# A change to a kernel

A Trainium2 kernel in raw Bass. Each change is traced through the code before it is run; then its result is given, and at the end why.

## The inputs

From the reference program:

~~~python
kernel_name = 'mk_conv_attn_hybrid_d2_conv_nchw128_6d66e5'
~~~

The reference program's inputs, by name, type and shape:

~~~text
x: float32 [8, 128, 56, 56]
L0_conv_offset_w: float32 [18, 128, 3, 3]
L0_conv_offset_b: float32 [18]
L0_conv_conv_w: float32 [128, 128, 3, 3]
L1_attn_Wq: float32 [128, 128]
L1_attn_Wk: float32 [128, 128]
L1_attn_Wv: float32 [128, 128]
L1_ffn_gate_w: float32 [64, 128]
L1_ffn_gate_b: float32 [64]
L1_ffn_weight1: float32 [64, 129, 512]
L1_ffn_weight2: float32 [64, 513, 128]
~~~

## The kernel

This version passes the check below. Parts that the changes do not touch are left out, as marked.

~~~python
from contextlib import ExitStack
import numpy as np
import concourse.bass as bass
from concourse import mybir
F32 = mybir.dt.float32
I32 = mybir.dt.int32
U32 = mybir.dt.uint32
ALU = mybir.AluOpType
ACT = mybir.ActivationFunctionType
AXX = mybir.AxisListType.X
P = 128
B, C, H, W = 8, 128, 56, 56
N = H * W
TILES = -(-N // P)
NP = TILES * P
LAST = N - (TILES - 1) * P
ALL = B * TILES
HP = H + 2
TAPS = 9
E = 64
TOP = 8
# ... lines 22 to 24 left out
CHUNK = 512
PER = CHUNK // P
# ... lines 27 to 33 left out
XW = 64
BLOCK = 2 * XW
PLANE = HP * BLOCK
RING = 5
# ... lines 38 to 42 left out
SLOTS = 32
T1_GROUPS = 4
LAG_S, LAG_V, LAG_T = 6, 7, 8
EXPERTS, WSLOTS = 4, 4
WHALF = EXPERTS * HID
NEG = -3.0e38
# ... lines 49 to 54 stand in the diff
    (1, "E", "vals", -1, 6), (1, "M", "query", -1, 6),
    (2, "L", "turn_xf", -1, 4),
    (3, "E", "logit", -1, 4), (3, "F", "gstat", 1, 0),
    (4, "L", "keys", 0, 0),
    (5, "E", "vals", 0, 0), (5, "M", "chunk", 1, 0), (5, "L", "query", 0, 0),
# ... lines 60 to 80 left out
SHARES = [(k, min(2 * CHUNK, N - k)) for k in range(0, N, 2 * CHUNK)]
# ... lines 82 to 91 left out
def misc_order():
    order = [("gstat", 0, 0)]
# ... lines 94 to 97 left out
    for step in range(END):
# ... lines 99 to 106 left out
    return sum((u[0] in MISC_BY_DVE) == mine for u in MISC_ORDER[:MISC_AT[use] + 1])
MISC_COUNT = {u: misc_count(u) for u in MISC_ORDER}
def chunks_of(i):
    total = (i + 1) * P
    return [(k, min(CHUNK, total - k)) for k in range(0, total, CHUNK)]
def chunks_in(t):
    return len(chunks_of(t % TILES)) if 0 <= t < ALL else 0
# ... lines 114 to 119 stand in the diff
    return [(b + 1, n)] if b + 1 < B and 0 <= n < ROW_GROUPS else []
def inner_rounds(step):
    return range(1, max(chunks_in(step - LAG_V), chunks_in(step - LAG_S) - 2, 2))
def ring_order():
    order = [("gstat", 0, 0)]
    for what, n in FIRST_ORDER:
# ... lines 126 to 131 stand in the diff
        order += misc_at(step, "E")
        order += [("rows", *k) for k in rows_of(step)]
# ... lines 134 to 144 stand in the diff
RING_AT = {u: k for k, u in enumerate(RING_ORDER)}
assert len(RING_AT) == len(RING_ORDER)
def slot(b, i):
    return ((GPI * b + i // PER) * PER + i % PER) % SLOTS
# ... lines 149 to 164 left out
        self.after, self.sem, self.n = after, sem, 0
# ... lines 166 to 169 left out
def hybrid_kernel(nc, x_cm, x_tok, off_w, off_b, conv_w, wq, wk, wv, gate_w, gate_b, w1, w2,
# ... lines 171 to 176 left out
    with ExitStack() as ctx:
# ... lines 178 to 182 left out
        ident = ctx.enter_context(nc.sbuf_tensor("ident", [P, P], F32))
# ... lines 184 to 193 left out
    r, at = k % WSLOTS, slice(k * EXPERTS, (k + 1) * EXPERTS)
# ... lines 195 to 200 left out
def first_part(nc, x_cm, x_tok, off_w, off_b, conv_w, wq, wk, wv, gate_w, gate_b, w1, w2, base, b1_t, b2, pooled, ident, shared, w_in,
               c_base, c_ident, c_mask, c_group, c_sel, pair_table, t2_dram, pm_dram, rz_dram):
    with ExitStack() as ctx:
        def sb(name, shape, dt=F32):
            return ctx.enter_context(nc.sbuf_tensor(name, shape, dt))
        def psum(name):
            return ctx.enter_context(nc.psum_tensor(name, [P, 512], F32))
# ... lines 208 to 213 stand in the diff
        offw_t = sb("offw_t", [P, TAPS, OFF_COLS])
        sel = sb("sel", [P, 18])
# ... lines 216 to 218 left out
        gate_t = sb("gate_t", [P, E])
        xpad = shared[:, 0:HP * XW]
# ... lines 221 to 230 stand in the diff
        g_cols = TAPS * 2 * C
        g = [shared[:, 2 * WHALF + r * g_cols:2 * WHALF + (r + 1) * g_cols].rearrange("p (n c) -> p n c", n=TAPS)
# ... lines 233 to 235 left out
        t1 = sb("t1", [P, T1_GROUPS * PER, C])
        bn_a, mv_a = sb("bn_a", [P, 6]), sb("mv_a", [P, T1_GROUPS * PER, 2])
# ... lines 238 to 259 stand in the diff
        pm_tok = middle[:, 0:TILES * E].rearrange("p (t e) -> p t e", e=E)
        qf, qi, tmp, fx1, eq, om, a = (
# ... lines 262 to 267 left out
        first_image = keys[:, 0:N]
        zero = prob[0:XW, 0:C]
# ... lines 270 to 276 stand in the diff
        x_in = sem("x_in")
# ... lines 278 to 283 left out
        stats_done, affine_done, normalised, indexed = (
            sem("stats_done"), sem("affine_done"), sem("normalised"), sem("indexed"))
        indexed_early = sem("indexed_early")
        rows_tp, rows_ev = sem("rows_tp"), sem("rows_ev")
# ... lines 288 to 293 stand in the diff
        replaced, lexp_done, rz_done, chosen = sem("replaced"), sem("lexp_done"), sem("rz_done"), sem("chosen")
        dve_link = sem("dve_link")
        def filled(after, use):
# ... lines 297 to 305 stand in the diff
            at = slot(b, k0 // P) * P
            return keys[:, at:at + w]
        block = ctx.enter_context(nc.Block())
        @block.sync
        def _(sp):
# ... lines 311 to 320 left out
            for dst, src in ((ident[:], c_ident), (raw_off, off_w.rearrange("o c a k -> o (c a k)")),
                             (group[:], c_group)):
                sp.dma_start(dst, src).then_inc(const_in, 16)
# ... lines 324 to 331 stand in the diff
            for r in range(2):
                for y, j in ((0, 0), (HP - 2, 1), (HP - 1, 0), (HP - 1, 1)):
                    sp.dma_start(cells[r][y * XW:(y + 1) * XW, j], zero).then_inc(border_in, 16)
            def load_tokens(k):
# ... lines 336 to 341 left out
                at, row = k % T1_GROUPS * PER, b * N + gr * CHUNK
# ... lines 343 to 345 left out
                else:
                    sp.dma_start(t1[0:LAST, at, :], x_tok[row:row + LAST]).then_inc(xt_in[k % T1_GROUPS], 16)
# ... lines 348 to 353 left out
            for step in range(END):
                b, s = image_of(step)
                t = step - LAG_T
                if 0 <= t < ALL:
                    tb, i = image_of(t)
# ... lines 359 to 375 left out
                if 0 <= b - 1 < B:
                    if s == LCHOSEN[-1] + 1:
# ... lines 378 to 380 left out
                        sp.dma_start(rz_dram[b - 1], rz[:]).then_inc(rz_out, 16)
# ... lines 382 to 402 left out
        def _(pool):
            after = Waits(pool)
            pool.memset(xpad[:], 0.0).then_inc(zeroed, 1)
            pool.memset(prob[:, 0:C], 0.0).then_inc(zeroed, 1)
            pool.memset(offw_t[:], 0.0).then_inc(zeroed, 1)
# ... lines 408 to 413 stand in the diff
                if t < TURN:
                    after(indexed_early, 1)
                else:
                    after(indexed, b + 1)
# ... lines 418 to 426 left out
        def _(act):
            after = Waits(act)
            def normalise(k, part):
# ... lines 430 to 432 left out
                given = first_image.rearrange("p (y x) -> p y x", x=W)[:, y0:y1, :] if k == 0 else inner
                act.activation(inner, given, ACT.Identity, bias=nb[:, 0:1], scale=rs[:, 0:1]).then_inc(normalised, 1)
            def scale_first(t, p):
# ... lines 436 to 441 left out
                for n in range(3 * p, 3 * p + 3):
                    first = g[t % RING][:, n, 0:C]
                    last = act.activation(first, first, ACT.Copy, scale=wa[:, b % 2, i * TAPS + n:i * TAPS + n + 1])
                last.then_inc(scaled, 1)
            def keep_samples(t, p):
                after(smp_tp, PIECES * t + p + 1)
                act.activation(smp_t[p][:], ring_bank(("smp", t, p))[:, 0:3 * P], ACT.Copy).then_inc(smp_ev, 1)
            def keep_rows(k, n):
# ... lines 450 to 452 left out
                act.activation(rows_out[at % 2][:], ring_bank(("rows", k, n))[:].rearrange("p (i c) -> p i c", c=C),
                               ACT.Copy).then_inc(rows_ev, 1)
            def keep_prob(t, c):
                w = chunks_of(t % TILES)[c][1]
                q = CHUNKS_BEFORE[t] + c
# ... lines 458 to 463 stand in the diff
                    return
                filled(after, use)
                if what == "chunk":
                    last = act.activation(offs[:, n % 2 * OFF_W:(n % 2 + 1) * OFF_W], ring_bank(use)[:, 0:OFF_W], ACT.Copy)
                elif what == "keys":
                    w = group_size(n) * P
                    after(scored, CHUNKS_BEFORE[max(b if n else b - 1, 0) * TILES])
# ... lines 471 to 477 stand in the diff
                    if k >= 2:
                        pb, pg = divmod(k - 2, GPI)
                        after(scored, CHUNKS_BEFORE[pb * TILES + pg * PER + group_size(pg)])
                    last = act.activation(qt[k % 2][:, 0:w], ring_bank(use)[:, 0:w], ACT.Copy)
                elif what == "turn_xf":
                    w = group_size(n) * P
                    last = act.activation(xf_t[:, 0:w], ring_bank(use)[:, 0:w], ACT.Copy)
                elif what == "logit":
                    w = min(CHUNK, N - n * CHUNK)
                    after(pm_out, 16 * b)
                    last = act.activation(logit[:, n * CHUNK:n * CHUNK + w], ring_bank(use)[0:E, 0:w], ACT.Identity,
                                          bias=gate_bias[:, 0:1])
# ... lines 490 to 500 left out
            act.activation(offw_t[:, :, 0:18], bank_r[3][:, 0:TAPS * 18].rearrange("p (t k) -> p t k", k=18),
                           ACT.Copy).then_inc(setup_ev, 1)
            for part in range(PARTS):
                normalise(0, part)
            for what, n in FIRST_ORDER:
                if what == "rows":
                    keep_rows(0, n)
                elif what == "setup":
                    after(setup_mm, 2)
                    for r in range(2):
                        act.activation(convw_t[:, 4 * r:4 * r + 4, :], ring_bank(("setup", 0, r))[:].rearrange("p (t o) -> p t o", o=P),
                                       ACT.Copy).then_inc(setup_ev, 1)
                    act.activation(convw_t[:, 8, :], ring_bank(("setup", 0, 2))[:, 0:P], ACT.Copy).then_inc(setup_ev, 1)
                    act.activation(wv_t[:], ring_bank(("setup", 0, 2))[:, P:2 * P], ACT.Copy).then_inc(setup_ev, 1)
                    act.activation(wqk[:], ring_bank(("setup", 0, 2))[:, 2 * P:3 * P], ACT.Copy, scale=SCALE).then_inc(setup_ev, 1)
                    act.activation(gate_t[:], ring_bank(("setup", 0, 2))[:, 3 * P:3 * P + E], ACT.Copy).then_inc(setup_ev, 1)
# ... lines 517 to 520 left out
            for step in range(END):
                b, s = image_of(step)
                v = step - LAG_V
                samples_first = step < ALL and chunks_in(step - LAG_S) == 1
                if samples_first:
                    for p in range(PIECES):
                        keep_samples(step, p)
# ... lines 528 to 540 stand in the diff
                    keep_rows(k, n)
                for use in misc_at(step, "F"):
                    keep_misc(use)
                if 0 <= b - 1 < B:
                    for k, (at, w) in enumerate(SHARES):
                        if s == LEXP[k]:
                            after(replaced, b)
# ... lines 548 to 565 stand in the diff
                    if early and pieces:
                        scale_first(step + 1, pieces.pop(0))
                    if c >= 2 and parts:
                        normalise(b + 1, parts.pop(0))
# ... lines 570 to 576 left out
        def _(dve):
            after = Waits(dve)
            link = Link(after, dve_link)
# ... lines 580 to 652 left out
            def index_rows(k, tiles):
# ... lines 654 to 657 left out
                dve.scalar_tensor_tensor(table_of(idx, k, tiles), qy, float(BLOCK), d, ALU.mult, ALU.add)\
                   .then_inc(indexed_early if tiles == EARLY_TILES else indexed, 1)
# ... lines 660 to 665 left out
            def add_second(t, p):
# ... lines 667 to 670 left out
                for n in range(3 * p, 3 * p + 3):
                    first = g[t % RING][:, n, 0:C]
                    last = dve.scalar_tensor_tensor(first, g[t % RING][:, n, C:],
                                                    wb[:, b % 2, i * TAPS + n:i * TAPS + n + 1], first,
                                                    ALU.mult, ALU.add)
                last.then_inc(sampled, 1)
            def keep_scores(t, c):
# ... lines 678 to 686 stand in the diff
                    return
                filled(after, use)
                if what == "gstat":
                    last = dve.tensor_copy(gstat[:, 0:2], ring_bank(use)[:, 0:2])
                elif what == "turn":
# ... lines 692 to 711 left out
            for p in range(PIECES):
                add_second(0, p)
# ... lines 714 to 725 stand in the diff
                    after(t2_done, t + 1)
                    link(dve.bn_stats(bn_b[:], t2[k % 2][:, j, :]))
                    dve.bn_aggr(mv_b[:, k % 2 * PER + j, :], bn_b[:]).then_inc(stats_b, 1)
                for c in range(min(chunks_in(ts), 3)):
                    keep_scores(ts, c)
                n = step - 1
                if 0 <= n < ALL and (n % TILES % PER == PER - 1 or n % TILES == TILES - 1):
                    nb_, i = image_of(n)
# ... lines 734 to 743 stand in the diff
                    m, k = i % PER + 1, GPI * tb + i // PER
                    at, first = k % 2 * PER, slot(tb, i - m + 1)
                    after(stats_b, t + 1)
                    if tb >= 1 and i >= PER:
                        filled(after, ("pooled", tb - 1, 0))
                    elif tb >= 2:
                        filled(after, ("pooled", tb - 2, 0))
                    y = rsqrt(mv_b[:, at:at + m, 1], m)
                    for j in range(m):
                        dve.tensor_scalar(xf[:, first + j, :], t2[k % 2][:, j, :], mv_b[:, at + j, 0:1], y[:, j:j + 1],
# ... lines 754 to 759 stand in the diff
                    after(xt_in[k % T1_GROUPS], 16 * (k // T1_GROUPS + 1))
                    dve.tensor_tensor(row, ring_bank(("conv", step, 0))[:, 0:P], row, ALU.add).then_inc(t1_done, 1)
# ... lines 762 to 780 stand in the diff
                    if s == STATS_A:
# ... lines 782 to 800 left out
                if 0 <= b - 1 < B:
                    if s == LREPLACE:
                        link(dve.max(top[:], best[:].rearrange("e n k -> e (n k)")))
                        dve.tensor_scalar(lmax[:], top[:, 0:1], -1.0, None, ALU.mult)
                        dve.match_replace(rest, top[:], logit[:, 0:N], NEG).then_inc(replaced, 1)
# ... lines 806 to 810 left out
                    if s == LCHOSEN[-1]:
                        after(rz_out, 16 * (b - 1))
                        link(dve.tensor_reduce(rz[:], zsum[:], AXX, ALU.add))
                        dve.reciprocal(rz[:], rz[:]).then_inc(rz_done, 1)
        @block.tensor
        def _(pe):
            after = Waits(pe)
            def free_ring(use):
                k = RING_AT[use]
                if k >= BANKS:
                    what, t, n = RING_ORDER[k - BANKS]
                    if what == "smp":
                        after(smp_ev, PIECES * t + n + 1)
                    elif what == "rows":
# ... lines 825 to 830 stand in the diff
                        after(setup_ev, (2, 3, 7)[n])
                    elif what != "prob":
                        emptied(after, (what, t, n))
                    else:
                        after(prob_ev, CHUNKS_BEFORE[t] + n + 1)
# ... lines 836 to 842 left out
            def fill_misc(use):
                what, b, n = use
                free_ring(use)
                bank = ring_bank(use)
# ... lines 847 to 849 left out
                elif what == "chunk":
                    after(normalised, PARTS * b + min(8 * n + 8, H - 1) * PARTS // H + 1)
                    rows = xpad[:].rearrange("p (y x) -> p y x", x=XW)
# ... lines 853 to 857 left out
                elif what == "turn":
                    emptied(after, ("chunk", b, min(2 * n + 1, OFF_CHUNKS - 1)))
                    for k in range(min(TURN, TILES - TURN * n)):
                        last = pe.matmul(bank[:, k * 18:(k + 1) * 18], offs[:, k * P:(k + 1) * P], sel[:],
                                         start=True, stop=True)
                elif what == "keys":
# ... lines 864 to 870 stand in the diff
                        last = pe.matmul(bank[:, k * P:(k + 1) * P], key_chunk(b, n * CHUNK + k * P, P), wv_t[:],
                                         start=True, stop=True)
                elif what == "query":
                    w = group_size(n) * P
                    last = pe.matmul(bank[:, 0:w], wqk[:], key_chunk(b, n * CHUNK, w), start=True, stop=True)
# ... lines 876 to 894 left out
                elif what == "turn_pooled":
                    emptied(after, ("pooled", b, 0))
                    last = pe.transpose(bank[:, 0:E], pooled_rows, ident[0:E, 0:E])
                last.then_inc(misc_mm, 1)
            after(const_in, 16 * 3)
            for n in range(TAPS):
                last = pe.transpose(bank_r[3][:, n * 18:(n + 1) * 18],
# ... lines 902 to 908 stand in the diff
                    turn_rows(0, k)
                elif what == "setup":
                    after(weights_in, 16 * 10)
                    first = [ring_bank(("setup", 0, r)) for r in range(3)]
                    for r in range(3):
                        free_ring(("setup", 0, r))
# ... lines 915 to 923 stand in the diff
                    fill_misc((what, 0, k))
            after(setup_ev, 7)
            for step in range(END):
                ts, v = step - LAG_S, step - LAG_V
                b, i = image_of(step)
                def turn_samples(p):
                    use = ("smp", step, p)
                    bank = ring_bank(use)
# ... lines 932 to 945 left out
                def scores(c):
                    tb, ti = image_of(ts)
                    k0, w = chunks_of(ti)[c]
# ... lines 949 to 954 stand in the diff
                    use = ("prob", v, c)
                    k0, w = chunks_of(v % TILES)[c]
                    after(exp_done, v + 1)
                    free_ring(use)
# ... lines 959 to 964 stand in the diff
                    q = CHUNKS_BEFORE[v] + c
                    after(prob_ev, q + 1)
                    if c == 0:
                        emptied(after, ("vals", tb, ti // PER))
# ... lines 969 to 978 stand in the diff
                for c in range(min(chunks_in(ts), 3)):
# ... lines 980 to 984 left out
                if step < ALL:
                    products(0)
# ... lines 987 to 1001 stand in the diff
                    if c - 1 < chunks_in(v):
                        attend(c - 1)
                    if c == 1:
                        for use in misc_at(step, "M"):
# ... lines 1006 to 1011 stand in the diff
    G = EXPERTS
# ... lines 1013 to 1016 left out
    PAIRS = B // 2
    CH = [(k, min(CHUNK, N - k)) for k in range(0, N, CHUNK)]
# ... lines 1019 to 1025 left out
    with ExitStack() as ctx:
        def sb(name, shape):
            return ctx.enter_context(nc.sbuf_tensor(name, shape, F32))
        def psum(name):
            return ctx.enter_context(nc.psum_tensor(name, [P, 512], F32))
        def sem(name):
            return ctx.enter_context(nc.semaphore(name))
# ... lines 1033 to 1036 left out
        rz = sb("rz_all", [P, PAIRS])
# ... lines 1038 to 1052 left out
        turned, biased = sem("turned"), sem("biased")
# ... lines 1054 to 1101 left out
        def _(act):
            act.wait_ge(padded, 1)
            act.wait_ge(padded_d, 1)
            act.activation(pooled_t[:, :, 0:B].rearrange("p e b -> p b e"), pooled[:], ACT.Copy).then_inc(pooled_ev, 1)
# ... lines 1106 to 1116 left out
            def keep_turned(units):
                for n in units:
                    if n % 2:
                        b, j = divmod(n, UNITS)
                        k0, w = CH[j]
                        act.wait_ge(res_tp, n + 1)
                        act.activation(res[:, b, k0:k0 + w], bank_q[1][:, 0:w], ACT.Copy).then_inc(res_a, 1)
            for k in range(ROUNDS + 3):
                if k < ROUNDS:
                    act.wait_ge(first_mm, k + 1)
                    if k >= 2:
                        act.wait_ge(turned, k - 1)
                    act.activation(hsb[k % 2][:], bank_h[k % 2][:], ACT.Copy).then_inc(first_ev, 1)
# ... lines 1130 to 1147 left out
        def _(dve):
            dve.memset(pooled_t[:, E // 2:, :], 0.0).then_inc(padded_d, 1)
            def keep_turned(units):
                for n in units:
                    if n % 2 == 0:
                        b, j = divmod(n, UNITS)
                        k0, w = CH[j]
                        dve.wait_ge(res_tp, n + 1)
                        dve.tensor_copy(res[:, b, k0:k0 + w], bank_q[0][:, 0:w]).then_inc(res_d, 1)
            for k in range(ROUNDS + 2):
                keep_turned(part_of_round(k, 0))
                t, y = k - 1, k - 2
                if 0 <= t < ROUNDS:
                    dve.wait_ge(turned, t + 1)
                    if t >= 2:
                        dve.wait_ge(gelued, t - 1)
                    bias = b1_t[:, t * G:(t + 1) * G, :].rearrange("p e j -> p j e")
# ... lines 1165 to 1185 left out
            for n in range(B * UNITS):
                q, h = divmod(n, 2)
                p, j = divmod(q, UNITS)
                k0, w = CH[j]
                piece = res[:, 2 * p + h, k0:k0 + w]
                dve.wait_ge(spreaded, n + 1)
                dve.tensor_tensor(piece, bank_r[n % 8][:, 0:w], piece, ALU.add).then_inc(added, 1)
        @block.tensor
        def _(pe):
            pe.wait_ge(pooled_ev, 1)
            def first(k):
# ... lines 1197 to 1203 left out
            def turn(k):
# ... lines 1205 to 1210 left out
                last.then_inc(turned, 1)
# ... lines 1212 to 1221 left out
            def turn_tokens(units):
                for n in units:
                    b, j = divmod(n, UNITS)
                    piece = 2 * b + (j >= HALF)
                    k0, w = CH[j]
# ... lines 1227 to 1247 left out
            for n in range(B * UNITS):
                q, h = divmod(n, 2)
                p, j = divmod(q, UNITS)
                k0, w = CH[j]
# ... lines 1252 to 1261 left out
def shape_constants():
    pixel = np.arange(TILES * P).reshape(TILES, P).T
    inside = pixel < N
    y = np.where(inside, pixel // W + 1, 1)
    x = np.where(inside, pixel % W + 1, 1)
# ... lines 1267 to 1273 stand in the diff
            ((of[:, None] == of[None, :]) * (GROUPS / C * XW / W)).astype(np.float32), sel]
def kernel(**inputs):
# ... lines 1276 to 1279 left out
    given = [x.reshape(B, C, N), np.ascontiguousarray(x.transpose(0, 2, 3, 1)).reshape(B * N, C)]
    given += [np.ascontiguousarray(inputs[n]) for n in _WEIGHTS] + shape_constants()
    arrays, args = {}, []
    for i, a in enumerate(given):
        arrays[f"in_{i}_dram"] = a
        args.append(nc.dram_tensor(f"in_{i}_dram", a.shape, mybir.dt.from_np(a.dtype), kind="ExternalInput").ap())
    args.append(nc.dram_tensor("out_dram", (B, C, N), F32, kind="ExternalOutput").ap())
# ... lines 1287 to 1289 left out
~~~

## The check

Each version is built for the chip and then run in the instruction-level simulator with its race detector on. The run must end, and the outputs must be finite and agree with the reference within bounds. A version can fail by a data race, a semaphore race, a deadlock, NaN or inf, wrong values, a read of memory that it has not written, or a refusal by the build. The simulator fills memory that was never written with NaN and refuses most reads of bytes that still belong to an earlier tile. The race detector takes semaphore waits and drains, with what follows from them, as order. Queue order serves between TensorE's matmuls and transposes, except in the row-tile case below; on another engine it does not order a compute instruction's write after an earlier compute instruction's read, whatever the distance. It also counts as data races, when nothing orders them, two engines on one PSUM bank and 32-partition quadrant, reads included; two matmuls from different row tiles of one tiling mode into one bank and quadrant; and two Pool instructions in which different Q7 cores both read or both write the same 16 partitions, the cores being counted from each operand's start partition. A wait on an engine's compute instruction covers its earlier compute instructions. Most reads of SBUF or PSUM bytes last written under another tensor's name are refused, padding included.

## Change 1, to the kernel above

~~~diff
--- before.py
+++ after.py
@@ -49,6 +49,9 @@
 EPS = 1e-5
 RSQRT_GUESS = float(0x5f3759df)
 MIDDLE = 12 * P
+BLK = 32
+BLKS = P // BLK
+WIDE = frozenset(range(4, TILES))
 END = ALL + 16
 MISC = (
     (0, "E", "vals", -1, 5), (0, "M", "query", -1, 5), (0, "L", "keys", -1, 6),
@@ -114,6 +117,10 @@
 CHUNKS_BEFORE = [0]
 for _t in range(ALL):
     CHUNKS_BEFORE.append(CHUNKS_BEFORE[-1] + chunks_in(_t))
+def is_wide(t):
+    return 0 <= t < ALL and t % TILES in WIDE
+def wide_before(t):
+    return sum(is_wide(u) for u in range(t))
 def rows_of(step):
     b, s = divmod(step, TILES)
     n = s - ROWS_STEP
@@ -126,6 +133,8 @@
         order += [("setup", 0, r) for r in range(3)] if what == "setup" else [(what, 0, n)]
     for step in range(END):
         ts, v = step - LAG_S, step - LAG_V
+        if is_wide(v):
+            order.append(("back", v, 0))
         if step < ALL:
             order += [("smp", step, p) for p in range(PIECES)]
         order += [("score", ts, c) for c in range(min(chunks_in(ts), 3))]
@@ -134,11 +143,14 @@
         if step < ALL:
             order.append(("conv", step, 0))
         order += misc_at(step, "F")
-        order += [("prob", v, c) for c in range(min(chunks_in(v), 2))]
+        turned = 0 if is_wide(v) else chunks_in(v)
+        order += [("prob", v, c) for c in range(min(turned, 2))]
         for c in inner_rounds(step):
-            order += [("prob", v, c + 1)] if c + 1 < chunks_in(v) else []
+            order += [("prob", v, c + 1)] if c + 1 < turned else []
             order += [("score", ts, c + 2)] if c + 2 < chunks_in(ts) else []
             order += misc_at(step, "M") if c == 1 else []
+        if is_wide(ts):
+            order.append(("cross", ts, 0))
         order += misc_at(step, "L")
     return order
 RING_ORDER = ring_order()
@@ -208,6 +220,7 @@
         def sem(name):
             return ctx.enter_context(nc.semaphore(name))
         mask = sb("mask", [P, CHUNK + P])
+        mask_wide = mask[:, CHUNK:].rearrange("p (b k) -> p b k", b=BLKS)
         group = sb("group", [P, P])
         off_bias = sb("off_bias", [P, 18])
         gate_bias = sb("gate_bias", [E, 1])
@@ -221,10 +234,8 @@
         offs = sb("offs", [P, 2 * OFF_W])
         pos_all = sb("pos", [P, TILES, 18])
         bn_x = offs[:, 0:OFF_CHUNKS * 6].rearrange("p (a k) -> p a k", k=6)
-        mv_x = sb("mv_x", [P, 2])
-        gstat = sb("gstat", [P, 4])
-        nb = sb("nb", [P, 1])
-        rs = sb("rs", [P, 1])
+        norm = sb("norm", [P, 8])
+        mv_x, gstat, nb, rs = norm[:, 0:2], norm[:, 2:6], norm[:, 6:7], norm[:, 7:8]
         wa = sb("wa", [P, 2, TILES * TAPS])
         wb = sb("wb", [P, 2, TILES * TAPS])
         idx = sb("idx", [P, 2, TILES * TAPS], U32)
@@ -238,22 +249,21 @@
         bn_b, mv_b = sb("bn_b", [P, 6]), sb("mv_b", [P, 2 * PER, 2])
         ln = sb("ln", [P, 5, PER])
         keys = sb("keys", [P, SLOTS * P])
-        vals = sb("vals", [P, SLOTS, P])
+        vals = sb("vals", [P, SLOTS, P + 1])
         qt = [sb(f"qt{r}", [P, CHUNK]) for r in range(2)]
         prob = sb("prob", [P, 2 * NP - P])
-        cmax = [sb(f"cmax{r}", [P, 8]) for r in range(2)]
-        nmax = [sb(f"nmax{r}", [P, 1]) for r in range(2)]
-        total = [sb(f"total{r}", [P, 1]) for r in range(2)]
+        cmax = [sb(f"cmax{r}", [P, 7, BLKS]) for r in range(2)]
+        nmax = [sb(f"nmax{r}", [P, BLKS]) for r in range(2)]
+        wmax, neg = sb("wmax", [P, BLKS]), sb("neg", [BLKS, BLK])
         inv_total = sb("inv_total", [P, 1])
         prob_t = [sb(f"prob_t{r}", [P, CHUNK]) for r in range(3)]
         t2 = [sb(f"t2_{r}", [P, PER, C]) for r in range(2)]
         xf = sb("xf", [P, SLOTS, C])
         xf_t = sb("xf_t", [P, CHUNK])
         logit = sb("logit", [E, NP])
-        lmax = sb("lmax", [E, 1])
-        zsum = sb("zsum", [E, len(SHARES)])
-        rz = sb("rz", [E, 1])
-        top = sb("top", [E, TOP])
+        route = sb("route", [E, 2 + len(SHARES) + TOP])
+        lmax, rz = route[:, 0:1], route[:, 1:2]
+        zsum, top = route[:, 2:2 + len(SHARES)], route[:, 2 + len(SHARES):]
         best = sb("best", [E, GPI, TOP])
         middle = prob[:, MIDDLE:MIDDLE + N]
         rest = middle[0:E, :]
@@ -270,7 +280,7 @@
         cells = [t.rearrange("(q j) c -> q j c", j=2) for t in pair_table]
         bank_r = [psum(f"bank_r{r}") for r in range(BANKS)]
         bank_o = psum("bank_o")
-        attn_ps = bank_o[:, 0:P]
+        attn_ps, total = bank_o[:, 0:P], bank_o[:, P:P + 1]
         const_in, weights_in, late_in = sem("const_in"), sem("weights_in"), sem("late_in")
         zeroed, border_in = sem("zeroed"), sem("border_in")
         setup_mm, setup_ev = sem("setup_mm"), sem("setup_ev")
@@ -288,6 +298,8 @@
         scaled, sampled, smp_tp, smp_ev = sem("scaled"), sem("sampled"), sem("smp_tp"), sem("smp_ev")
         conv_done, t1_done, stats_a, xn_done = sem("conv_done"), sem("t1_done"), sem("stats_a"), sem("xn_done")
         scored, score_ev, max_done, exp_done = sem("scored"), sem("score_ev"), sem("max_done"), sem("exp_done")
+        score_copied, wide_max, cross_mm, crossed, back_mm = (
+            sem("score_copied"), sem("wide_max"), sem("cross_mm"), sem("crossed"), sem("back_mm"))
         prob_tp, prob_ev = sem("prob_tp"), sem("prob_ev")
         attended, t2_done, stats_b, xf_done = sem("attended"), sem("t2_done"), sem("stats_b"), sem("xf_done")
         misc_mm, misc_ev_a, misc_ev_d = sem("misc_mm"), sem("misc_ev_a"), sem("misc_ev_d")
@@ -297,9 +309,15 @@
             after(misc_mm, MISC_AT[use] + 1)
         def emptied(after, use):
             after(misc_ev_d if use[0] in MISC_BY_DVE else misc_ev_a, MISC_COUNT[use])
+        def prob_start(t):
+            return 0 if t % 2 == 0 else 2 * NP - P - (t % TILES + 1) * P
         def prob_at(t, k0, w):
-            start = 0 if t % 2 == 0 else 2 * NP - P - (t % TILES + 1) * P
-            return prob[:, start + k0:start + k0 + w]
+            return prob[:, prob_start(t) + k0:prob_start(t) + k0 + w]
+        def prob_blocks(t, k0, w):
+            start, n = prob_start(t), t % TILES + 1
+            return prob[:, start:start + n * P].rearrange("p (b k) -> p b k", b=BLKS)[:, :, k0 // BLKS:(k0 + w) // BLKS]
+        def wide_scores_before(t):
+            return sum(chunks_in(u) for u in range(t) if is_wide(u))
         def ring_bank(use):
             return bank_r[RING_AT[use] % BANKS]
         def key_chunk(b, k0, w):
@@ -324,8 +342,8 @@
             for dst, src in ((sel[:], c_sel), (off_bias[:], off_b.unsqueeze(0).broadcast_to([P, 18])),
                              (base, c_base.rearrange("p (t k) -> p t k", k=18)),
                              (raw_conv, conv_w.rearrange("o c a k -> o (c a k)")),
-                             (vals[:, 0, :], wq), (vals[:, 1, :], wk), (vals[:, 2, :], wv),
-                             (vals[0:E, 3, :], gate_w), (mask[:], c_mask),
+                             (vals[:, 0, 0:P], wq), (vals[:, 1, 0:P], wk), (vals[:, 2, 0:P], wv),
+                             (vals[0:E, 3, 0:P], gate_w), (mask[:], c_mask),
                              (gate_bias[:], gate_b.rearrange("(e a) -> e a", a=1))):
                 sp.dma_start(dst, src).then_inc(weights_in, 16)
             after(zeroed, 6)
@@ -408,6 +426,7 @@
             pool.memset(offs[:], 0.0).then_inc(zeroed, 1)
             pool.memset(t1[:], 0.0).then_inc(zeroed, 1)
             pool.memset(logit[:], 0.0).then_inc(zeroed, 1)
+            pool.memset(vals[:, :, P:], 1.0).then_inc(zeroed, 1)
             after(border_in, 16 * 8)
             for t in range(ALL):
                 b, i = image_of(t)
@@ -458,6 +477,19 @@
                 after(prob_tp, q + 1)
                 act.activation(prob_t[q % 3][:, 0:w], ring_bank(("prob", t, c))[:, 0:w], ACT.Copy)\
                    .then_inc(prob_ev, 1)
+            def copy_scores(t, c):
+                if not is_wide(t):
+                    return
+                k0, w = chunks_of(t % TILES)[c]
+                q = CHUNKS_BEFORE[t] + c
+                after(score_ev, q + 1)
+                if c == 0:
+                    after(prob_ev, CHUNKS_BEFORE[max(t - 1, 0)])
+                if t % TILES >= MIDDLE // P:
+                    after(indexed, min(t // TILES + 2, B))
+                act.activation(prob_blocks(t, k0, w),
+                               ring_bank(("score", t, c))[:, 0:w].rearrange("p (b k) -> p b k", b=BLKS), ACT.Copy)\
+                   .then_inc(score_copied, 1)
             def keep_misc(use):
                 what, b, n = use
                 if what in MISC_BY_DVE:
@@ -471,7 +503,7 @@
                     last = act.activation(key_chunk(b, n * CHUNK, w), ring_bank(use)[:, 0:w], ACT.Copy)
                 elif what == "vals":
                     at, m = slot(b, n * PER), group_size(n)
-                    last = act.activation(vals[:, at:at + m, :],
+                    last = act.activation(vals[:, at:at + m, 0:P],
                                           ring_bank(use)[:, 0:m * P].rearrange("p (t c) -> p t c", c=P), ACT.Copy)
                 elif what == "query":
                     w, k = group_size(n) * P, GPI * b + n
@@ -528,13 +560,19 @@
                 if 0 <= v < ALL:
                     r = v % 2
                     after(max_done, v + 1)
-                    after(t2_done, v - 1)
-                    row = prob_at(v, 0, (v % TILES + 1) * P)
-                    act.activation(row, row, ACT.Exp, bias=nmax[r][:, 0:1], accum_out=total[r][:, 0:1])\
-                       .then_inc(exp_done, 1)
+                    if is_wide(v):
+                        rows = prob_blocks(v, 0, (v % TILES + 1) * P)
+                        for k in range(BLKS):
+                            last = act.activation(rows[:, k, :], rows[:, k, :], ACT.Exp, bias=nmax[r][:, k:k + 1])
+                    else:
+                        row = prob_at(v, 0, (v % TILES + 1) * P)
+                        last = act.activation(row, row, ACT.Exp, bias=nmax[r][:, 0:1])
+                    last.then_inc(exp_done, 1)
                 if step < ALL and not samples_first:
                     for p in range(PIECES):
                         keep_samples(step, p)
+                for c in range(min(chunks_in(step - LAG_S), 3)):
+                    copy_scores(step - LAG_S, c)
                 for use in misc_at(step, "E"):
                     keep_misc(use)
                 for k, n in rows_of(step):
@@ -548,18 +586,21 @@
                             after(rz_done, b - 1)
                             act.activation(logit[:, at:at + w], logit[:, at:at + w], ACT.Exp, bias=lmax[:, 0:1],
                                            accum_out=zsum[:, k:k + 1]).then_inc(lexp_done, 1)
-                if chunks_in(v):
+                turned = 0 if is_wide(v) else chunks_in(v)
+                if turned:
                     keep_prob(v, 0)
                 parts = list(range(PARTS)) if s == NORMALISE and b + 1 < B else []
                 early = chunks_in(v) >= 3
                 pieces = list(range(PIECES)) if step + 1 < ALL else []
                 while pieces and not early:
                     scale_first(step + 1, pieces.pop(0))
-                if chunks_in(v) >= 2:
+                if turned >= 2:
                     keep_prob(v, 1)
                 for c in inner_rounds(step):
-                    if c + 1 < chunks_in(v):
+                    if c + 1 < turned:
                         keep_prob(v, c + 1)
+                    if c + 2 < chunks_in(step - LAG_S):
+                        copy_scores(step - LAG_S, c + 2)
                     if c == 1:
                         for use in misc_at(step, "M"):
                             keep_misc(use)
@@ -678,9 +719,24 @@
                 k0, w = chunks_of(t % TILES)[c]
                 q = CHUNKS_BEFORE[t] + c
                 after(scored, q + 1)
-                m = mask[:, CHUNK + P - w:] if c == chunks_in(t) - 1 else mask[:, 0:w]
+                if is_wide(t):
+                    bank = ring_bank(("score", t, c))[:, 0:w].rearrange("p (b k) -> p b k", b=BLKS)
+                    if c == chunks_in(t) - 1:
+                        link(dve.tensor_tensor(bank[:, :, w // BLKS - BLK:], bank[:, :, w // BLKS - BLK:], mask_wide, ALU.add))
+                    dve.tensor_reduce(cmax[t % 2][:, c, :], bank, AXX, ALU.max).then_inc(score_ev, 1)
+                    return
+                m = mask[:, CHUNK - w:CHUNK] if c == chunks_in(t) - 1 else mask[:, 0:1].broadcast_to([P, w])
                 dve.tensor_tensor_reduce(prob_at(t, k0, w), ring_bank(("score", t, c))[:, 0:w], m, 1.0, NEG, ALU.add, ALU.max,
-                                         cmax[t % 2][:, c:c + 1]).then_inc(score_ev, 1)
+                                         cmax[t % 2][:, c, 0:1]).then_inc(score_ev, 1)
+            def turn_blocks(t, c):
+                k0, w = chunks_of(t % TILES)[c]
+                q = CHUNKS_BEFORE[t] + c
+                after(exp_done, t + 1)
+                after(attended, q - 2)
+                if c == 0 and not is_wide(t - 1):
+                    after(prob_ev, q)
+                dve.transpose(prob_t[q % 3][:, 0:w].rearrange("p (j b q) -> p b j q", b=BLKS, q=BLK),
+                              prob_blocks(t, k0, w).rearrange("p b (j k) -> p b j k", k=BLK)).then_inc(prob_ev, 1)
             def keep_misc(use):
                 what, b, n = use
                 if what not in MISC_BY_DVE:
@@ -714,12 +770,15 @@
             for step in range(END):
                 b, s = image_of(step)
                 ts, v, t = step - LAG_S, step - LAG_V, step - LAG_T
+                if is_wide(v):
+                    after(back_mm, wide_before(v + 1))
+                    after(exp_done, v - 1)
+                    dve.tensor_copy(nmax[v % 2][:], ring_bank(("back", v, 0))[:, 0:BLKS]).then_inc(max_done, 1)
                 if 0 <= t < ALL:
                     tb, i = image_of(t)
                     k, j = GPI * tb + i // PER, i % PER
-                    after(exp_done, t + 1)
-                    link(dve.reciprocal(inv_total[:], total[t % 2][:]))
-                    after(attended, t + 1)
+                    after(attended, CHUNKS_BEFORE[t + 1])
+                    link(dve.reciprocal(inv_total[:], total))
                     after(t2_out[k % 2], 16 * (k // 2))
                     dve.scalar_tensor_tensor(t2[k % 2][:, j, :], attn_ps, inv_total[:, 0:1], t1[:, t1_slot(t), :],
                                              ALU.mult, ALU.add).then_inc(t2_done, 1)
@@ -734,10 +793,10 @@
                     m = i % PER + 1
                     at, first = t1_slot(n - m + 1), slot(nb_, i - m + 1)
                     after(stats_a, n + 1)
-                    after(attended, (nb_ if i >= PER else nb_ - 1) * TILES)
+                    after(attended, CHUNKS_BEFORE[max(nb_ if i >= PER else nb_ - 1, 0) * TILES])
                     y = rsqrt(mv_a[:, at:at + m, 1], m)
                     for j in range(m):
-                        dve.tensor_scalar(vals[:, first + j, :], t1[:, at + j, :], mv_a[:, at + j, 0:1], y[:, j:j + 1],
+                        dve.tensor_scalar(vals[:, first + j, 0:P], t1[:, at + j, :], mv_a[:, at + j, 0:1], y[:, j:j + 1],
                                           ALU.subtract, ALU.mult).then_inc(xn_done, 1)
                 if 0 <= t < ALL and (t % TILES % PER == PER - 1 or t % TILES == TILES - 1):
                     tb, i = image_of(t)
@@ -754,6 +813,9 @@
                                           ALU.subtract, ALU.mult).then_inc(xf_done, 1)
                 for use in misc_at(step, "E") + misc_at(step, "F"):
                     keep_misc(use)
+                blocks = list(range(chunks_in(v))) if is_wide(v) else []
+                if blocks:
+                    turn_blocks(v, blocks.pop(0))
                 if step < ALL:
                     k, row = GPI * b + s // PER, t1[:, t1_slot(step), :]
                     after(conv_done, step + 1)
@@ -762,19 +824,33 @@
                     after(t1_done, step + 1)
                     link(dve.bn_stats(bn_a[:], row))
                     dve.bn_aggr(mv_a[:, t1_slot(step), :], bn_a[:]).then_inc(stats_a, 1)
+                if blocks:
+                    turn_blocks(v, blocks.pop(0))
                 pieces = list(range(PIECES)) if step + 1 < ALL else []
                 for c in inner_rounds(step):
+                    if blocks:
+                        turn_blocks(v, blocks.pop(0))
                     if c + 2 < chunks_in(ts):
                         keep_scores(ts, c + 2)
                     if chunks_in(v) >= 4 and c >= 2 and pieces:
                         add_second(step + 1, pieces.pop(0))
                 if 0 <= ts < ALL:
                     after(score_ev, CHUNKS_BEFORE[ts + 1])
-                    after(exp_done, ts - 1)
-                    dve.tensor_reduce(nmax[ts % 2][:, 0:1], cmax[ts % 2][:, 0:chunks_in(ts)], AXX, ALU.max,
-                                      negate=True).then_inc(max_done, 1)
+                    given = cmax[ts % 2][:, 0:chunks_in(ts), :].rearrange("p c b -> p b c")
+                    if is_wide(ts):
+                        after(cross_mm, wide_before(ts))
+                        dve.tensor_reduce(wmax[:], given, AXX, ALU.max).then_inc(wide_max, 1)
+                    else:
+                        after(exp_done, ts - 1)
+                        dve.tensor_reduce(nmax[ts % 2][:, 0:1], given[:, 0, :], AXX, ALU.max, negate=True)\
+                           .then_inc(max_done, 1)
                 for p in pieces:
                     add_second(step + 1, p)
+                if is_wide(ts):
+                    after(cross_mm, wide_before(ts + 1))
+                    after(back_mm, wide_before(ts))
+                    dve.tensor_reduce(neg[:], ring_bank(("cross", ts, 0))[0:BLKS, 0:P].rearrange("b (i q) -> b q i", i=BLKS),
+                                      AXX, ALU.max, negate=True).then_inc(crossed, 1)
                 for use in misc_at(step, "M") + misc_at(step, "L"):
                     keep_misc(use)
                 if b + 1 < B:
@@ -825,6 +901,12 @@
                         after(rows_ev, ROW_GROUPS * t + n + 1)
                     elif what == "score":
                         after(score_ev, CHUNKS_BEFORE[t] + n + 1)
+                        if is_wide(t):
+                            after(score_copied, wide_scores_before(t) + n + 1)
+                    elif what == "cross":
+                        after(crossed, wide_before(t + 1))
+                    elif what == "back":
+                        after(max_done, t + 1)
                     elif what == "conv":
                         after(t1_done, t + 1)
                     elif what == "setup":
@@ -864,7 +946,7 @@
                     at, m = slot(b, n * PER), group_size(n)
                     after(xn_done, b * TILES + n * PER + m)
                     for k in range(m):
-                        last = pe.transpose(bank[:, k * P:(k + 1) * P], vals[:, at + k, :], ident[:])
+                        last = pe.transpose(bank[:, k * P:(k + 1) * P], vals[:, at + k, 0:P], ident[:])
                 elif what == "vals":
                     emptied(after, ("keys", b, n))
                     for k in range(group_size(n)):
@@ -902,7 +984,7 @@
                                     raw_off.rearrange("o (c t) -> o c t", t=TAPS)[:, :, n], ident[0:18, 0:18])
             last.then_inc(setup_mm, 1)
             fill_misc(("gstat", 0, 0))
-            after(zeroed, 6)
+            after(zeroed, 7)
             after(setup_ev, 1)
             for what, k in FIRST_ORDER:
                 if what == "rows":
@@ -915,9 +997,9 @@
                     for n in range(TAPS):
                         pe.transpose(first[n // 4][:, n % 4 * P:(n % 4 + 1) * P],
                                      raw_conv.rearrange("o (c t) -> o c t", t=TAPS)[:, :, n], ident[:])
-                    pe.transpose(first[2][:, P:2 * P], vals[:, 2, :], ident[:])
-                    pe.matmul(first[2][:, 2 * P:3 * P], vals[:, 0, :], vals[:, 1, :], start=True, stop=True)
-                    pe.transpose(first[2][:, 3 * P:3 * P + E], vals[0:E, 3, :], ident[0:E, 0:E]).then_inc(setup_mm, 1)
+                    pe.transpose(first[2][:, P:2 * P], vals[:, 2, 0:P], ident[:])
+                    pe.matmul(first[2][:, 2 * P:3 * P], vals[:, 0, 0:P], vals[:, 1, 0:P], start=True, stop=True)
+                    pe.transpose(first[2][:, 3 * P:3 * P + E], vals[0:E, 3, 0:P], ident[0:E, 0:E]).then_inc(setup_mm, 1)
                 else:
                     if what == "turn":
                         after(weights_in, 16 * 10)
@@ -949,6 +1031,15 @@
                     emptied(after, ("query", tb, ti // PER))
                     free_ring(("score", ts, c))
                     k, at = GPI * tb + ti // PER, ti % PER * P
+                    if is_wide(ts):
+                        bank, cols = ring_bank(("score", ts, c)), w // BLKS
+                        sets = key_chunk(tb, k0, w).rearrange("p (j i k) -> p i j k", i=BLKS, k=BLK)
+                        for n in range(BLKS):
+                            for m in range(BLKS):
+                                last = pe.matmul(bank[m * BLK:(m + 1) * BLK, n * cols:(n + 1) * cols].rearrange("q (j k) -> q j k", k=BLK),
+                                                 qt[k % 2][:, at + n * BLK:at + (n + 1) * BLK], sets[:, m], start=True, stop=True)
+                        last.then_inc(scored, 1)
+                        return
                     pe.matmul(ring_bank(("score", ts, c))[:, 0:w], qt[k % 2][:, at:at + P], key_chunk(tb, k0, w),
                               start=True, stop=True).then_inc(scored, 1)
                 def turn_prob(c):
@@ -959,6 +1050,18 @@
                     for n in range(w // P):
                         last = pe.transpose(ring_bank(use)[:, n * P:(n + 1) * P], prob_at(v, k0 + n * P, P), ident[:])
                     last.then_inc(prob_tp, 1)
+                def cross():
+                    free_ring(("cross", ts, 0))
+                    after(wide_max, wide_before(ts + 1))
+                    pe.transpose(ring_bank(("cross", ts, 0))[0:BLKS, 0:P], wmax[:], ident[:]).then_inc(cross_mm, 1)
+                def back():
+                    use = ("back", v, 0)
+                    free_ring(use)
+                    after(crossed, wide_before(v + 1))
+                    for m in range(BLKS):
+                        last = pe.matmul(ring_bank(use)[m * BLK:(m + 1) * BLK, 0:BLKS], neg[:], ident[0:BLKS, 0:BLKS],
+                                         start=True, stop=True)
+                    last.then_inc(back_mm, 1)
                 def attend(c):
                     tb, ti = image_of(v)
                     k0, w = chunks_of(ti)[c]
@@ -969,10 +1072,11 @@
                         after(t2_done, v)
                     for n in range(w // P):
                         at = k0 // P + n
-                        last = pe.matmul(attn_ps, prob_t[q % 3][:, n * P:(n + 1) * P], vals[:, slot(tb, at), :],
+                        last = pe.matmul(bank_o[:, 0:P + 1], prob_t[q % 3][:, n * P:(n + 1) * P], vals[:, slot(tb, at), :],
                                          start=(at == 0), stop=(at == ti))
-                    if c == chunks_in(v) - 1:
-                        last.then_inc(attended, 1)
+                    last.then_inc(attended, 1)
+                if is_wide(v):
+                    back()
                 if step < ALL:
                     for p in range(PIECES):
                         turn_samples(p)
@@ -987,15 +1091,16 @@
                     products(1)
                 for use in misc_at(step, "F"):
                     fill_misc(use)
-                if chunks_in(v):
+                turned = 0 if is_wide(v) else chunks_in(v)
+                if turned:
                     turn_prob(0)
                 if step < ALL:
                     products(2)
-                if chunks_in(v) >= 2:
+                if turned >= 2:
                     turn_prob(1)
                 rounds = inner_rounds(step)
                 for c in rounds:
-                    if c + 1 < chunks_in(v):
+                    if c + 1 < turned:
                         turn_prob(c + 1)
                     if c + 2 < chunks_in(ts):
                         scores(c + 2)
@@ -1006,6 +1111,8 @@
                             fill_misc(use)
                 if rounds.stop - 1 < chunks_in(v):
                     attend(rounds.stop - 1)
+                if is_wide(ts):
+                    cross()
                 for use in misc_at(step, "L"):
                     fill_misc(use)
 def second_part(nc, w1, w2, b1_t, b2, pooled, ident, shared, w_in, t2_dram, pm_dram, rz_dram, o_dram, out):
@@ -1267,7 +1374,10 @@
     tap = np.arange(TAPS)
     base = np.concatenate([y[:, :, None] + (tap // 3 - 1), x[:, :, None] + (tap % 3 - 1)], axis=2)
     mask = np.zeros((P, CHUNK + P), np.float32)
-    mask[:, CHUNK:] = np.where(np.arange(P)[None, :] > np.arange(P)[:, None], NEG, 0.0)
+    row, col = np.arange(P)[:, None], np.arange(P)[None, :]
+    mask[:, CHUNK - P:CHUNK] = np.where(col > row, NEG, 0.0)
+    key, query = row // BLK * BLK + col % BLK, col // BLK * BLK + row % BLK
+    mask[:, CHUNK:] = np.where(key > query, NEG, 0.0)
     of = np.arange(P) // (C // GROUPS)
     sel = (np.arange(P)[:, None] % OFF_COLS == np.arange(18)[None, :]).astype(np.float32)
     return [base.reshape(P, TILES * 18).astype(np.float32), np.eye(P, dtype=np.float32), mask,
~~~

### Trace

1. Hunks, in order.
 - Constants: BLK 32, BLKS 4, WIDE = tiles 4..24 of each image.
 - `is_wide`, `wide_before`; ring order gains "back" and "cross" and drops "prob" for wide tiles.
 - `mask_wide`; mv_x, gstat, nb and rs packed in `norm`; lmax, rz, zsum and top packed in `route`.
 - `vals` gets a 129th column; cmax is [P,7,4], nmax [P,4]; wmax and neg are new; `total` moves to `bank_o[:, P:P+1]`.
 - Semaphores score_copied, wide_max, cross_mm, crossed, back_mm; helpers prob_start and prob_blocks.
 - DMAs narrow to `0:P`; Pool adds a seventh `zeroed` memset, of the ones column.
 - ACT: copy_scores, four Exps per wide tile, keep_prob only for narrow tiles.
 - DVE: masked reduce in PSUM, turn_blocks, back copy, cross reduce, reciprocal of PSUM `total`.
 - PE: 16 score matmuls for wide tiles, cross, back, `attended` once per chunk.
 - Mask constant relaid.

2. Wide score layout. For block n and residue m the output is `bank[m*BLK:(m+1)*BLK, n*cols:...]`, with stationary queries at+32n and moving keys `sets[:, m]`, so key = 128j+32m+k. Partition 32m+q, block n, column (j,k) therefore holds query 32n+q against key 128j+32m+k. The mask has key = row//32*32+col%32 and query = col//32*32+row%32: the same mapping. It is added to the last 32 columns of each block, which are the last j. Values agree. The 16 matmuls differ only in column tile, with K=128, so no row tiles conflict.

3. Maximum. wmax[32m+q, n] is transposed to [n, 32m+q]; `"b (i q) -> b q i"` gives neg[n,q]; back multiplies by a 4x4 identity, giving nmax[32m+q, n] for every m. Exp block k uses `nmax[r][:, k:k + 1]`. Consistent. The chain wide_max, cross_mm, crossed, back_mm, max_done is counted by wide_before on both sides: tile 4 waits for 1 at each link.

4. Transposition. The DVE works on 32x32 blocks, as the Trainium skill's Vector page states. In[32m+q, n, j, k] goes to out[32m+k, j, n, q], and columns (j b q) make prob_t[:, j*128+32n+q] with key 32m+k on partitions: exactly the stationary operand for attend. Nothing is wrong in value here.

5. Ones column. Pool writes `vals[:, :, P:]` as 1.0 and increments zeroed to 7; PE does `after(zeroed, 7)` before FIRST_ORDER. Printed later writers use 0:P. Column 128 of bank_o becomes the row sum, and 129 fp32 columns fit one bank. DVE reads `total` after `after(attended, CHUNKS_BEFORE[t + 1])`, and PE restarts bank_o after `after(t2_done, v)`. Closed. The earlier t2_done wait on Exp guarded only the old SBUF total, which is gone.

6. Score banks. ACT copies after `after(score_ev, q + 1)`, so it follows the DVE mask and reduce on that bank. free_ring for a wide score waits for score_ev and for `wide_scores_before(t) + n + 1` on score_copied. Tile 4: chunks 0 and 1 give 1 and 2. Closed. The prob region of tile t was read by t-2; `after(prob_ev, CHUNKS_BEFORE[max(t - 1, 0)])` covers that.

7. Exp reads what ACT's own copy wrote. Does a wait lie between? In many steps scaled, waited on by add_second before `crossed`, follows the copies on ACT. For tile 24 (7 chunks), copy 6 is in round 4 while the pieces go in rounds 1 to 3, so scaled alone does not cover it; misc increments might, but their deciding lines are left out. This remains a possible race, not a shown one.

8. The prob counters. Numbers first: chunks per tile are ceil((i+1)/4), so image 0 has 4*(1+2+3+4+5+6)+7 = 91, and CHUNKS_BEFORE[25] = 91.
 - prob_ev: ACT for narrow tiles, DVE turn_blocks for every wide chunk. So prob_ev counts all chunks, as `after(prob_ev, q + 1)` in attend needs. DVE takes over from ACT at tile 4 with `after(prob_ev, q)`, q=4, so the increments there are ordered.
 - prob_tp: its printed increment is `last.then_inc(prob_tp, 1)` in turn_prob.

9. How often does turn_prob run? PE has `turned = 0 if is_wide(v) else chunks_in(v)`, so only for tiles 0..3 of an image, one chunk each. After image 0 prob_tp is 4. The reader is keep_prob, with the unchanged context lines `q = CHUNKS_BEFORE[t] + c` and `after(prob_tp, q + 1)`.
 - t=0: q=0, waits for 1, gets 1.
 - t=3: q=3, waits for 4, gets 4.
 - t=4..24: keep_prob is not called.
 - t=25 (image 1, tile 0): q=91, waits for 92. PE's turn_prob(0) brings prob_tp to 5.
 Over the whole run prob_tp can reach only 8*4 = 32, so 92 is never met.

10. Does anything else release ACT? turn_blocks increments prob_ev, not prob_tp; cross and back use their own semaphores. No printed line adds the missing 87. ACT stops at step 32 (v=25). PE's attend for tile 25 needs prob_ev 92, which only that ACT instruction would give; DVE then stalls on scaled. All three stop.

11. Other places. `attended` readers shown are rescaled to CHUNKS_BEFORE. For narrow tiles there is a single chunk, and `mask[:, CHUNK - w:CHUNK]` ends in the triangle: tile 3 has w=512 and mask 0:512. Correct. Space growth is small: 128 bytes for vals and tens for the rest.

12. Weighing. Step 7 is only possible and hangs on unseen lines. Step 9 is certain on every schedule: a counter that only narrow tiles raise is awaited with an index over all chunks. Image 0 should run through, and the run is then expected to stop for ever at the first tile of image 1.

Verdict before the run: it deadlocks (chance of passing: 3 in 100).

### Result

The version failed with a data race.

~~~text
RaceCondition: Single-core race (core 0)
READ(prob) without proper synchronization with prior op WRITE(prob) which is Activation instruction #639, but this READ is only synchronized with Activation instructions through #638.
Prior Instruction I-7124 : ACT Activation wait:S[score_ev]>=91 out=[dt.float32@prob_set+768:[[6272, 128], [800, 4], [1, 32]]] in=[dt.float32@bank_r5_set:[[512, 128], [1, 128]], 0, 1, 0] func=ActivationFunctionType.Copy  update:S[score_copied]++1
Current Instruction I-7135 : ACT Activation wait:S[max_done]>=25 out=[dt.float32@prob_set:[[6272, 128], [1, 800]]] in=[dt.float32@prob_set:[[6272, 128], [1, 800]], dt.float32@nmax0_set:[[4, 128], [1, 1]], 1, 0] func=ActivationFunctionType.Exp 
~~~

## Trying a fix

Step 7 found the fault: I-7124, the tile 24 copy behind `score_ev` 91, writes the `prob` columns that Exp I-7135 reads, with only ACT #638 covered. The Exp needs a wait on its copies. Step 9's separate prob_tp stall at tile 25 is mended too, by not counting wide chunks.

~~~diff
--- before.py
+++ after.py
@@ -475,5 +475,5 @@
                 w = chunks_of(t % TILES)[c][1]
                 q = CHUNKS_BEFORE[t] + c
-                after(prob_tp, q + 1)
+                after(prob_tp, q + 1 - wide_scores_before(t))
                 act.activation(prob_t[q % 3][:, 0:w], ring_bank(("prob", t, c))[:, 0:w], ACT.Copy)\
                    .then_inc(prob_ev, 1)
@@ -562,4 +562,5 @@
                     after(max_done, v + 1)
                     if is_wide(v):
+                        after(score_copied, wide_scores_before(v + 1))
                         rows = prob_blocks(v, 0, (v % TILES + 1) * P)
                         for k in range(BLKS):
~~~

At tile 24 the Exp waits for 87 copies, all issued by ACT in earlier steps, so the wait closes the race without a cycle. At tile 25 keep_prob waits for 92 - 87 = 5, which turn_prob supplies. No space is added. The risk is images 1 to 7, never yet run: reuse of the middle of `prob` or a wait behind left-out lines could still race. A pass is somewhat more likely than not. Chance of passing: 68 in 100.

The patched version passed the check.

The pass bears out both waits together; neither hunk was run alone, and the patched version was not run on a chip. It cures the race with a completion wait and gives up nothing visible: the copies are issued a step earlier. "only ACT #638 covered" should be cover through #638. "images 1 to 7, never yet run" is too broad: at the stop, step 31, `image_of(step)` already gives image 1.

## Why change 1 failed

What decides is that queue order on ACT does not serve as order between its own write and a later read; that comes from the check's terms. Before the change DVE wrote the scores into `prob`, and `max_done`, raised by a later DVE instruction, covered those writes. With ACT as the writer, it leads back to `score_ev`, which precedes the copy, and not to copy 6.

The second fault has its own rule: a wait must count the units that its counter counts. `prob_tp` had counted all chunks; after the change only narrow ones raise it.

The Trainium skill's Vector engine page measures stale same-engine reads, mostly on DVE. On a chip, ACT instructions such as the sample copies stand between this pair, so harm there is unclear.

The trace in hindsight. Step 7 reached the very copy and reader, "copy 6 is in round 4 while the pieces go in rounds 1 to 3", then set the race down as only possible because misc increments might cover it. The Exp's own wait was not followed back to its end: `max_done` comes through `back_mm`, `crossed` and `wide_max` from `score_ev`, none of which waits for copy 6. In step 31 the sample copies precede the Exp, and they likely lead back to `scaled`, again before copy 6.

Step 12 then ranked by certainty and ignored time: the Exp of tile 24 is in step 31, the `prob_tp` wait of 92 in step 32. "Image 0 should run through" was false.

Steps 8 to 10 count the second fault correctly. The race stopped the run first, so that hang was not run; the patched version mends it before it could show.

Step 3 errs slightly: tile 4's Exp waits for `max_done` 5, not 1. Step 11's "tens for the rest" is too low, though harmless: per partition the two `cmax` tensors grow by 160 bytes together, and `neg` takes 128.

To carry over. When a change makes one ACT instruction write what a later ACT instruction reads, follow the reader's waits back to a completion after the last write, and try the largest tile, where incidental cover from other work may run out first. Place two faults by loop step before ranking them.
